# A change to a kernel

A Trainium2 kernel in raw Bass. Each change is traced through the code before it is run; then its result is given, and at the end why.

## The inputs

From the reference program:

~~~python
kernel_name = 'mk_adj_preln_d4_adj_r2_2770e9'
~~~

The reference program's inputs, by name, type and shape:

~~~text
x: float32 [16, 512, 128]
adj: float32 [512, 512]
L0_gnn_alpha_train: float32 [512]
L0_gnn_w: float32 [128, 128]
L0_gnn_d: float32 [128]
L0_gnn_fc_in_w: float32 [128, 128]
L0_gnn_fc_in_b: float32 [128]
L1_gnn_W1: float32 [128, 128]
L1_gnn_b1: float32 [128]
L1_gnn_W2: float32 [128, 128]
L1_gnn_b2: float32 [128]
L2_gnn_W1: float32 [256, 128]
L2_gnn_b1: float32 [256]
L2_gnn_g1: float32 [256]
L2_gnn_be1: float32 [256]
L2_gnn_W2: float32 [128, 256]
L2_gnn_b2: float32 [128]
L2_gnn_g2: float32 [128]
L2_gnn_be2: float32 [128]
L3_gnn_Wg0: float32 [128, 128]
L3_gnn_bg0: float32 [128]
L3_gnn_Wg1: float32 [128, 128]
L3_gnn_bg1: float32 [128]
L3_gnn_Wih: float32 [4, 512, 128]
L3_gnn_Whh: float32 [4, 512, 128]
L3_gnn_bih: float32 [4, 512]
L3_gnn_bhh: float32 [4, 512]
~~~

## The kernel

This version passes the check below. Parts that the changes do not touch are left out, as marked.

~~~python
from contextlib import ExitStack, contextmanager
import numpy as np
import concourse.bass as bass
from concourse import mybir
F32 = mybir.dt.float32
U32 = mybir.dt.uint32
ALU = mybir.AluOpType
ACT = mybir.ActivationFunctionType
AX = mybir.AxisListType
ds = bass.ds
P = 128
NB = 16
N = 512
KB = N // P
D = 128
EULER = 8
DT = 1.0 / EULER
HID2 = 256
LOCAL = 7
LEVELS = 9
NEWTON = 8
BIG = 1e30
FAR = -10.0
TOL = 8.0 * 2.0 ** -24
TIE = 2.0 ** -24
EPS = 1e-5
SKIPS = 4
REFLECTIONS = N - 2
PANEL = P // 2
PANELS = N // PANEL
def turns_of(p):
    k, turns = p * PANEL // P, min(PANEL, REFLECTIONS - p * PANEL) // 2
    if p % 2 == 0 or p == PANELS - 1:
        return [(0, turns, k)]
    return [(0, turns - 1, k), (turns - 1, 1, k + 1)]
def xcol_base(k, b):
    return KB + sum(P * (KB - q) for q in range(k)) - k * P * (KB - k) - (KB - 1 - b)
def reflections(eng, ch, step):
    def panel(p):
        k = p * PANEL // P
        for first, count, kb in turns_of(p):
            if count == 1:
                for s in range(2):
                    step(p, p * PANEL + 2 * first + s, 2 * first + s, s, k, kb)
                continue
            with (ch.loop(count) if ch else eng.Fori(0, count)) as t:
                for s in range(2):
                    step(p, t * 2 + (p * PANEL + s), t * 2 + s, s, k, kb)
    return panel
LSTM_PLAN = [(p, {1: 1, 2: 2, 3: 2, 4: 4}[p], N // p) for p in range(1, SKIPS + 1)]
UNITS = sum(NB // nbt // 2 * p for p, nbt, _ in LSTM_PLAN)
def parts_before(p):
    return sum(NB // nbt // 2 * 4 * (q - 1) for q, nbt, _ in LSTM_PLAN if q < p)
COLS = {}
def _pack(name, n):
    COLS[name] = (sum(c for _, c in COLS.values()), n)
for _name, _n in (("alpha", KB), ("d", 1), ("b1", 1), ("l2b1", 2), ("l2g1", 2), ("l2be1", 2),
                  ("l2b2", 1), ("l2g2", 1), ("l2be2", 1), ("bih", SKIPS * 4), ("bhh", SKIPS * 4)):
    _pack(_name, _n)
NCOLS = sum(c for _, c in COLS.values())
class Chain:
    def __init__(self, eng, sem):
        self.eng, self.sem, self.n = eng, sem, 0
    def go(self, ins):
        ins.then_inc(self.sem, 1)
        self.n += 1
    def step(self, ins):
        self.go(ins)
        self.wait()
    def wait(self):
        if self.n:
            self.eng.wait_ge(self.sem, self.n)
    def restart(self):
        self.wait()
        self.eng.sem_clear(self.sem)
        self.n = 0
    @contextmanager
    def loop(self, count):
        self.restart()
        with self.eng.Fori(0, count) as i:
            yield i
            self.restart()
def build(nc, t, out):
    with ExitStack() as ctx:
        def sb(name, shape, dt=F32):
            return ctx.enter_context(nc.sbuf_tensor(name, shape, dt))
        def sem(name):
            return ctx.enter_context(nc.semaphore(name))
        X = sb("X", [P, NB, KB, D])
        H = sb("H", [P, NB, KB, D])
        C = sb("C", [P, NB * N])
        Ct = C[:, :].rearrange("p (b n) -> p b n", b=NB)
        Cn = C[:, :].rearrange("p (b k d) -> p b k d", b=NB, k=KB)
        WK = sb("WK", [P, 2 * KB, N])
        A = WK[:, 0:KB, :]
        below = WK[:, KB:2 * KB, :]
        adjT = sb("adjT", [P, KB, N])
        ahT = sb("ahT", [P, KB, N])
        eye = sb("eye", [P, KB, N + 1])
        LT = sb("LT", [P, KB, N])
        V = sb("V", [P, KB, N])
        QT = sb("QT", [P, KB, N])
        UT = QT
        U = LT
        ones = sb("ones", [P, P])
# ... lines 106 to 131 left out
        ps = ctx.enter_context(nc.psum_tensor("ps", [P, 8, 512], F32))
        Hf = H[:, :, :, :].rearrange("p b k d -> p (b k d)")
        def big(base, k):
            return base[:, k * KB * N:(k + 1) * KB * N].rearrange("p (k n) -> p k n", k=KB)
        DO, RR, TT, LE = (big(Hf, k) for k in range(4))
        VV, DG_, MM, XT_ = (big(C[:, :], k) for k in range(4))
# ... lines 138 to 144 left out
        RL = WK[:, 2:6, :]
        def lstm_buf(k, n):
            return Hf[:, k * N:(k + n) * N].rearrange("p (s n) -> p s n", s=n)
        gates = [lstm_buf(0, 4), lstm_buf(4, 4)]
        cell, ctanh, hid, ig = (lstm_buf(8 + 2 * k, 2) for k in range(4))
        HT0 = V[:, :, :]
        wcol = {k: cols[:, o:o + n] for k, (o, n) in COLS.items()}
        W = {n: wts[:, k, :] for k, n in enumerate(
            ("fcT", "wT", "W1", "W2", "l2W1a", "l2W1b", "l2W2a", "l2W2b", "Wg0", "Wg1", "M2"))}
        ident = same[:, 0, :]
        WihT = V[:, :, :]
        WhhT = QT[:, :, :]
        names = ("loaded", "lstm_loaded", "stored", "dchain", "achain", "pchain",
                 "ones_ready",
# ... lines 159 to 177 left out
        S = {n: sem(n) for n in names}
        gate_ps = [sem(f"gate_ps{s}") for s in range(2)]
        gate_sb = [sem(f"gate_sb{s}") for s in range(2)]
        cell_ready = [sem(f"cell_ready{s}") for s in range(2)]
        cell_tanh = [sem(f"cell_tanh{s}") for s in range(2)]
        hid_ready = [sem(f"hid_ready{s}") for s in range(2)]
        def row_of(r, jb, w):
            o = (P * jb // w) * w
            return r[:, o:o + w]
        def qt_of(jb, w):
            return row_of(QT[:, jb, :], jb, w)
        def lstm_view(b0, nbt, p, nw, k):
            v = Ct[:, ds(b0, nbt), 0:nw * p]
            if p == 1:
                return v
            return v.rearrange("q b (w s) -> q b w s", s=p)[:, :, :, k]
        al = sb("al", [P, KB])
        lbias = sb("lbias", [P, SKIPS * 4])
        CN = ("D", "z", "rho", "kept", "gone", "zk", "Ds", "ub", "zn", "has", "gap0", "gap", "hg", "f", "neg", "pos",
              "right", "o", "dk", "dn", "lo", "hi", "mu", "fp", "psi", "phi", "D1", "D2", "p12", "a", "b", "cc", "disc",
              "root", "den", "t1", "t2", "zz", "sgn", "mu2")
        def small(name):
            return sm[:, 12 + CN.index(name), :]
        LOADS = 12
        block = ctx.enter_context(nc.Block())
        @block.sync
        def _(sp):
# ... lines 205 to 212 left out
            sp.dma_start(WihT, t["wih"]).then_inc(S["lstm_loaded"], 16)
            sp.dma_start(WhhT, t["whh"]).then_inc(S["lstm_loaded"], 16)
            for b in range(0, NB, 4):
                sp.wait_ge(S["out_ready"], b + 4)
# ... lines 217 to 219 left out
        def _(pe):
            mm = nc.tensor.matmul
            def turn(dst, src):
                return nc.tensor.transpose(dst, src, ident)
            pe.wait_ge(S["loaded"], 16 * LOADS)
            pe.wait_ge(S["ones_ready"], 1)
# ... lines 226 to 234 left out
            mm(ps[:, 4, 0:D], W["wT"], urow[:, 0:D], start=True, stop=True).then_inc(S["m2_ps"], 1)
            def turn_chunk(done, g):
                for q in range(4):
                    if q >= 2 or not isinstance(done, int) or done > 0:
                        pe.wait_ge(S["tr_sb"], done + q - 1)
                    for nb in range(KB):
                        m = turn(ps[:, q % 2, nb * P:(nb + 1) * P], H[:, 4 * g + q, nb, :])
                    m.then_inc(S["tr_ps"], 1)
            pe.wait_ge(S["lt_ready"], 1)
            pe.wait_ge(S["ln_out"], NB)
            for g in range(4):
# ... lines 246 to 249 left out
                for nb in range(KB):
                    for q in range(4):
                        mm(ps[:, 2 + nb, q * D:(q + 1) * D], HT0[:, q, nb * P:(nb + 1) * P], W["fcT"],
                           start=True, stop=False)
                        m = mm(ps[:, 2 + nb, q * D:(q + 1) * D], ones[0:1, :], rows[0:1, 0, :],
                               start=False, stop=True)
                    m.then_inc(S["fc_ps"], 1)
            pe.wait_ge(S["fc_done"], 16)
            with pe.Fori(0, EULER) as s:
                for g in range(4):
                    turn_chunk(s * 16 + 4 * g + 16, g)
                    pe.wait_ge(S["tr_sb"], s * 16 + 4 * g + 20)
                    for nb in range(KB):
                        for mb in range(KB):
                            mm(ps[:, 2 + nb, :], LT[:, mb, nb * P:(nb + 1) * P], H[:, 4 * g:4 * g + 4, mb, :],
                               start=(mb == 0), stop=False, skip_group_check=True)
                        for q in range(4):
                            m = mm(ps[:, 2 + nb, q * D:(q + 1) * D], HT0[:, q, nb * P:(nb + 1) * P],
                                   W["M2"], start=False, stop=(q == 3), skip_group_check=True)
                        m.then_inc(S["eu_ps"], 1)
                    pe.wait_ge(S["eu_done"], s * 16 + 4 * g + 4)
            def row_select(s, k, kb):
                mm(ps[:, 3 - s, k * P:N], selc[:, 1 - s:2 - s].broadcast_to([P, P]), A[:, kb, k * P:N],
                   start=True, stop=False, skip_group_check=True)
            def keep_clock(k, n):
                for _ in range(n if k < KB - 1 else 0):
                    mm(ps[:, 7, k * P:N], ident, eye[:, 0, k * P:N], start=True, stop=True)
            def row_weights(p, i):
                pe.wait_ge(S["stack_ready"], i + (p + 1))
                mm(ps[:, 5, 0:1], MN, stack[:, ds(i + 1, 1)], start=True, stop=True).then_inc(S["cg_ps"], 1)
            def add_row(i, s, k):
                pe.wait_ge(S["cg_ready"], i + 1)
                mm(ps[:, 2 + s, k * P:N], cg[:, 0:1].broadcast_to([P, P]), stack[:, k * P:N],
                   start=False, stop=True, skip_group_check=True).then_inc(S["g_ps"], 1)
            def reflect(p, i, j, s, k, kb):
                for b in range(k, KB):
# ... lines 286 to 290 left out
                    mm(ps[:, 1, k * P:N], xcol[:, b:b + 1].broadcast_to([P, P]), A[:, b, k * P:N],
                       start=(b == k), stop=False, skip_group_check=True)
                if k == KB - 1:
                    row_weights(p, i)
# ... lines 295 to 298 left out
                mm(ps[:, 1, k * P:N], cy[:, 0:1].broadcast_to([P, P]), stack[:, k * P:N],
                   start=False, stop=True, skip_group_check=True).then_inc(S["ay_ps"], 1)
                keep_clock(k, 1)
                pe.wait_ge(S["zeroed"], i + 1)
# ... lines 303 to 308 left out
            mm(ps[:, 2, :], ident[:, 1:2].broadcast_to([P, P]), A[:, 0, :],
               start=True, stop=False, skip_group_check=True)
            panel = reflections(pe, None, reflect)
            for p in range(PANELS):
# ... lines 313 to 438 left out
                    for h in range(2):
                        m = mm(ps[:, 4 * s + h, :], W[("l2W1a", "l2W1b")[h]],
                               Ct[:, ds(2 * i + s, 1), :].rearrange("p o n -> p (o n)"), start=True, stop=True)
                    m.then_inc(S["d_y_ps"], 1)
                for s in range(2):
                    pe.wait_ge(S["d_r_sb"], 4 * i + 2 * s + 2)
                    for h in range(2):
                        m = mm(ps[:, 4 * s + 2, :], W[("l2W2a", "l2W2b")[h]], RL[:, 2 * s + h, :],
                               start=(h == 0), stop=(h == 1))
                    m.then_inc(S["d_o_ps"], 1)
                pe.wait_ge(S["d_o_sb"], 4 * i + 4)
            with pe.Fori(0, NB // 2) as i:
                for s in range(2):
                    pe.wait_ge(S["e_sb"], 2 * i + s + 1)
                    for nb in range(KB):
                        m = turn(ps[:, 4 * s, nb * P:(nb + 1) * P], RL[:, s, nb * P:(nb + 1) * P])
                    m.then_inc(S["e_ps"], 1)
                pe.wait_ge(S["e_done"], 2 * i + 2)
            pe.wait_ge(S["ln_out"], 4 * NB)
            with pe.Fori(0, NB // 2) as i:
                for s in range(2):
                    pe.wait_ge(S["st3"], 2 * i + s + 1)
                    for nb in range(KB):
                        m = mm(ps[:, 4 * s, :], HS[:, s, nb * P:(nb + 1) * P], adjT[:, nb, :],
                               start=(nb == 0), stop=(nb == KB - 1))
                    m.then_inc(S["g_agg_ps"], 1)
                for s in range(2):
                    pe.wait_ge(S["g_agg_sb"], 2 * i + s + 1)
                    for nb in range(KB):
                        c = slice(nb * P, (nb + 1) * P)
                        mm(ps[:, 4 * s + 1, c], RL[:, s, c], W["Wg0"], start=True, stop=False)
                        m = mm(ps[:, 4 * s + 1, c], rsrow[0:1, c], rows[0:1, 2, :], start=False, stop=True)
                    m.then_inc(S["g_h_ps"], 1)
                for s in range(2):
                    pe.wait_ge(S["g_h_sb"], 2 * i + s + 1)
                    for nb in range(KB):
                        m = mm(ps[:, 4 * s + 2, :], HS2[:, s, nb * P:(nb + 1) * P], adjT[:, nb, :],
                               start=(nb == 0), stop=(nb == KB - 1))
                    m.then_inc(S["g_agg2_ps"], 1)
                for s in range(2):
                    pe.wait_ge(S["g_agg2_sb"], 2 * i + s + 1)
                    mm(ps[:, 4 * s + 3, :], W["Wg1"], RL[:, 2 + s, :], start=True, stop=False)
                    mm(ps[:, 4 * s + 3, :], rows[0:1, 3, :], rsrow[0:1, :], start=False,
                       stop=True).then_inc(S["g_t_ps"], 1)
                pe.wait_ge(S["g_t_sb"], 2 * i + 2)
            pe.wait_ge(S["lstm_loaded"], 32)
            base = 0
            for p, nbt, nw in LSTM_PLAN:
                turns = NB // nbt // 2
                M = nbt * nw
                if p > 1:
                    for s in range(2):
                        pe.wait_ge(hid_ready[s], base)
                with pe.Fori(0, turns) as i:
                    for k in range(p):
                        for s in range(2):
                            if p > 1:
                                pe.wait_ge(hid_ready[s], i * p + (base + k))
                            for q in range(4):
                                m = mm(ps[:, 4 * s + q, 0:M], WihT[:, p - 1, q * P:(q + 1) * P],
                                       lstm_view((i * 2 + s) * nbt, nbt, p, nw, k), start=True, stop=(k == 0))
                                if k > 0:
                                    m = mm(ps[:, 4 * s + q, 0:M], WhhT[:, p - 1, q * P:(q + 1) * P],
                                           hid[:, s, 0:M], start=False, stop=True)
                            m.then_inc(gate_ps[s], 1)
                    if p == 1:
                        for s in range(2):
                            pe.wait_ge(hid_ready[s], i + 1)
                base += turns * p
            with pe.Fori(0, NB // 2) as i:
                for s in range(2):
                    pe.wait_ge(S["st4"], 2 * i + s + 1)
                    for nb in range(KB):
                        m = turn(ps[:, 4 * s, nb * P:(nb + 1) * P], HS[:, s, nb * P:(nb + 1) * P])
                    m.then_inc(S["out_ps"], 1)
                pe.wait_ge(S["out_ready"], 2 * i + 2)
        @block.gpsimd
        def _(pool):
            def stage(staged, used):
                with pool.Fori(0, NB // 2) as i:
                    for s in range(2):
                        nc.gpsimd.tensor_copy(HS[:, s, :].rearrange("p (k d) -> p k d", k=KB),
                                              H[:, ds(i * 2 + s, 1), :, :].rearrange("p o k d -> p (o k) d"))\
                            .then_inc(staged, 1)
                    pool.wait_ge(used, i * 2 + 2)
            ch = Chain(pool, S["pchain"])
            go, step = ch.go, ch.step
            g_ = nc.gpsimd
            def reflect(p, i, j, s, k, kb):
                pool.wait_ge(S["s_ready"], i + 1)
                go(g_.tensor_tensor(mark[:], ident[:, ds(j, 1)], ident[:, ds(j + PANEL, 1)], ALU.add))
                go(g_.tensor_copy(selc[:, 1 - s:2 - s], ident[:, ds(i + (2 - kb * P), 1)]))
                step(g_.tensor_copy(ecol[:, k:KB].unsqueeze(2), eye[:, k:KB, ds(i + 1, 1)]))
                step(g_.tensor_scalar(ecol[:, k:KB], ecol[:, k:KB], tsc[:, 7:8], None, ALU.mult))
                step(g_.tensor_tensor(V[:, k:KB, ds(i, 1)], ecol[:, k:KB].unsqueeze(2), xcol[:, k:KB].unsqueeze(2), ALU.add))
                pool.wait_ge(S["ay_ps"], i + 1)
                g_.tensor_copy(A[:, k:KB, ds(i + 1, 1)], zeros[:, k:KB].unsqueeze(2)).then_inc(S["zeroed"], 1)
            panel = reflections(pool, ch, reflect)
            for p in range(PANELS):
                panel(p)
            pool.wait_ge(S["ln_out"], 2 * NB)
            pool.wait_ge(S["ut_sb"], 1)
            stage(S["st1"], S["agg_ps"])
            pool.wait_ge(S["ln_out"], 3 * NB)
            stage(S["st2"], S["c_agg_ps"])
            pool.wait_ge(S["ln_out"], 4 * NB)
            stage(S["st3"], S["g_agg_ps"])
            for s in range(2):
                pool.wait_ge(hid_ready[s], UNITS)
            with pool.Fori(0, NB // 2) as i:
                for s in range(2):
                    nc.gpsimd.tensor_copy(HS[:, s, :], Ct[:, ds(i * 2 + s, 1), :].rearrange("p o n -> p (o n)"))\
                        .then_inc(S["st4"], 1)
                pool.wait_ge(S["out_ps"], i * 2 + 2)
        @block.scalar
        def _(act):
            fn = nc.scalar.activation
            def ln(k):
                act.wait_ge(S["ln_in"], 2 * k + 1)
                fn(lnc[:, 1, :], lnc[:, 0, :], ACT.Sqrt).then_inc(S["ln_root"], 1)
                act.wait_ge(S["ln_in"], 2 * k + 2)
                for b in range(NB):
                    for nb in range(KB):
                        c = b * KB + nb
                        m = fn(H[:, b, nb, :], X[:, b, nb, :], ACT.Relu, bias=lnc[:, 3, c:c + 1],
                               scale=lnc[:, 2, c:c + 1])
                    m.then_inc(S["ln_out"], 1)
            act.wait_ge(S["loaded"], 16 * LOADS)
            fn(al[:], wcol["alpha"], ACT.Sigmoid).then_inc(S["alpha_sig"], 1)
            act.wait_ge(S["pre_sqrt_in"], 1)
            fn(sm[:, 2:4, :], sm[:, 0:2, :], ACT.Sqrt).then_inc(S["pre_sqrt_out"], 1)
            ln(0)
            def copy_turned(done):
                for q in range(4):
                    act.wait_ge(S["tr_ps"], done + q + 1)
                    fn(HT0[:, q, :], ps[:, q % 2, :], ACT.Copy).then_inc(S["tr_sb"], 1)
            for g in range(4):
# ... lines 576 to 579 left out
            def row_weights(i):
                act.wait_ge(S["cg_ps"], i + 1)
                fn(cg[:], ps[:, 5, 0:1], ACT.Copy).then_inc(S["cg_ready"], 1)
# ... lines 583 to 604 left out
            def merge(lv, w):
                with act.Fori(0, NEWTON) as i:
                    act.wait_ge(S["disc_ready"], lv * (NEWTON + 1) + i + 1)
                    fn(small("root"), small("disc"), ACT.Sqrt).then_inc(S["sqrt_ready"], 1)
                act.wait_ge(S["disc_ready"], lv * (NEWTON + 1) + NEWTON + 1)
                fn(small("root"), small("disc"), ACT.Sqrt).then_inc(S["sqrt_ready"], 1)
                act.wait_ge(S["vt_ps"], lv + 1)
                fn(TT[:, :, 0:w], ps[:, 4:8, 0:w], ACT.Copy).then_inc(S["vt_sb"], 1)
                act.wait_ge(S["qn_ps"], lv + 1)
                for jb in range(KB):
                    m = fn(row_of(QT[:, jb, :], jb, w), ps[:, jb, 0:w], ACT.Copy)
                m.then_inc(S["qn_sb"], 1)
# ... lines 617 to 631 left out
                fn(qrow[:], ps[:, 5, :], ACT.Copy).then_inc(S["w_sb"], 1)
            act.wait_ge(S["ut_ps"], 1)
            fn(UT[:, :, :], ps[:, 0:4, :], ACT.Copy).then_inc(S["ut_sb"], 1)
            ln(1)
            with act.Fori(0, NB // 2) as i:
                for s in range(2):
                    act.wait_ge(S["agg_ps"], i * 2 + s + 1)
                    fn(AG[:, s, :], ps[:, 4 * s, :], ACT.Copy).then_inc(S["agg_sb"], 1)
                for s in range(2):
                    act.wait_ge(S["h1_ps"], i * 2 + s + 1)
                    fn(HR[:, s, :], ps[:, 4 * s + 1, :], ACT.Relu, bias=wcol["b1"]).then_inc(S["h1_sb"], 1)
            ln(2)
            with act.Fori(0, NB // 2) as i:
                for s in range(2):
                    act.wait_ge(S["c_agg_ps"], i * 2 + s + 1)
                    fn(Ct[:, ds(i * 2 + s, 1), :].rearrange("p o n -> p (o n)"), ps[:, 4 * s, :], ACT.Copy)\
                        .then_inc(S["c_agg_sb"], 1)
            act.wait_ge(S["bn1_in"], 1)
            fn(bn[:, 4:6], bn[:, 2:4], ACT.Sqrt).then_inc(S["bn1_root"], 1)
            act.wait_ge(S["bn1_in"], 2)
            with act.Fori(0, NB // 2) as i:
                for s in range(2):
                    act.wait_ge(S["d_y_ps"], i * 2 + s + 1)
                    for h in range(2):
                        fn(RL[:, 2 * s + h, :], ps[:, 4 * s + h, :], ACT.Relu, bias=bn[:, 8 + h:9 + h],
                           scale=bn[:, 6 + h:7 + h]).then_inc(S["d_r_sb"], 1)
            act.wait_ge(S["bn2_in"], 1)
            fn(bn[:, 2:3], bn[:, 1:2], ACT.Sqrt).then_inc(S["bn2_root"], 1)
            act.wait_ge(S["bn2_in"], 2)
            with act.Fori(0, NB // 2) as i:
                for s in range(2):
                    fn(RL[:, s, :], H[:, ds(i * 2 + s, 1), :, :].rearrange("p o k d -> p (o k d)"), ACT.Identity,
                       bias=bn[:, 5:6], scale=bn[:, 4:5]).then_inc(S["e_sb"], 1)
                act.wait_ge(S["e_ps"], i * 2 + 2)
            ln(3)
            with act.Fori(0, NB // 2) as i:
                for s in range(2):
                    act.wait_ge(S["g_agg_ps"], i * 2 + s + 1)
                    fn(RL[:, s, :], ps[:, 4 * s, :], ACT.Copy).then_inc(S["g_agg_sb"], 1)
                for s in range(2):
                    act.wait_ge(S["g_h_ps"], i * 2 + s + 1)
                    fn(HS2[:, s, :], ps[:, 4 * s + 1, :], ACT.Relu).then_inc(S["g_h_sb"], 1)
                for s in range(2):
                    act.wait_ge(S["g_agg2_ps"], i * 2 + s + 1)
                    fn(RL[:, 2 + s, :], ps[:, 4 * s + 2, :], ACT.Copy).then_inc(S["g_agg2_sb"], 1)
                for s in range(2):
                    act.wait_ge(S["g_t_ps"], i * 2 + s + 1)
                    fn(Ct[:, ds(i * 2 + s, 1), :].rearrange("p o n -> p (o n)"), ps[:, 4 * s + 3, :], ACT.Relu)\
                        .then_inc(S["g_t_sb"], 1)
            base = 0
            act.wait_ge(S["lstm_bias"], 1)
            for p, nbt, nw in LSTM_PLAN:
                turns, M = NB // nbt // 2, nbt * nw
                with act.Fori(0, turns) as i:
                    for k in range(p):
                        n = i * p + (base + k)
                        for s in range(2):
                            act.wait_ge(gate_ps[s], n + 1)
                            for q in ((0, 2, 3) if k == 0 else range(4)):
                                m = fn(gates[s][:, q, 0:M], ps[:, 4 * s + q, 0:M],
                                       ACT.Tanh if q == 2 else ACT.Sigmoid,
                                       bias=lbias[:, 4 * (p - 1) + q:4 * (p - 1) + q + 1])
                            m.then_inc(gate_sb[s], 1)
                        for s in range(2):
                            act.wait_ge(cell_ready[s], n + 1)
                            fn(ctanh[:, s, 0:M], cell[:, s, 0:M], ACT.Tanh).then_inc(cell_tanh[s], 1)
                base += turns * p
        @block.vector
        def _(dve):
            v = nc.vector
            ch = Chain(dve, S["dchain"])
            go, step = ch.go, ch.step
            tt, ts_, stt = v.tensor_tensor, v.tensor_scalar, v.scalar_tensor_tensor
            def ttr(out, a, b, acc, scale=1.0, init=0.0):
                return v.tensor_tensor_reduce(out=out, in0=a, in1=b, scale=scale, scalar=init, op0=ALU.mult,
                                              op1=ALU.add, accum_out=acc)
            def ln(k):
                for c in range(NB * KB):
                    go(v.bn_stats(lnst[:, c, :], X[:, c // KB, c % KB, :]))
                ch.wait()
                for c in range(NB * KB):
                    go(v.bn_aggr(lnmv[:, c, :], lnst[:, c, :]))
                ch.wait()
                ts_(lnc[:, 0, :], lnmv[:, :, 1], EPS, None, ALU.add).then_inc(S["ln_in"], 1)
                dve.wait_ge(S["ln_root"], k + 1)
                inv_root(lnc[:, 2, :], lnc[:, 0, :], lnc[:, 1, :], lnc[:, 3, :])
                stt(lnc[:, 3, :], lnmv[:, :, 0], -1.0, lnc[:, 2, :], ALU.mult, ALU.mult).then_inc(S["ln_in"], 1)
            def inv_root(dst, x, root, tmp):
                step(v.reciprocal(tmp, root))
                step(tt(tmp, tmp, x, ALU.mult))
                step(tt(tmp, tmp, root, ALU.add))
                step(v.reciprocal(tmp, tmp))
                step(ts_(dst, tmp, 2.0, None, ALU.mult))
            v.memset(ones[:], 1.0).then_inc(S["ones_ready"], 1)
            dve.wait_ge(S["loaded"], 16 * LOADS)
            go(v.tensor_reduce(sm[:, 8, :], A, AX.X, ALU.add))
            go(v.tensor_reduce(sm[:, 9, :], adjT[:, :, :], AX.X, ALU.add))
            for b in range(KB):
                go(ttr(LT[:, b, :], A[:, b, :], eye[:, b, 0:N], sm[:, 10, b:b + 1]))
            ch.wait()
            step(tt(sm[:, 8, :], sm[:, 8, :], sm[:, 9, :], ALU.add))
            deg, has = sm[:, 4, :], sm[:, 5, :]
            step(tt(deg, sm[:, 8, :], sm[:, 10, :], ALU.subtract))
            go(ts_(has, deg, 0.0, None, ALU.is_gt))
            step(ts_(sm[:, 6, :], deg, 0.0, None, ALU.is_le))
            go(tt(sm[:, 0, :], deg, sm[:, 6, :], ALU.add))
            step(ts_(sm[:, 1, :], deg, 1.0, None, ALU.add))
            v.tensor_copy(sm[:, 9, :], deg).then_inc(S["pre_sqrt_in"], 1)
            dve.wait_ge(S["pre_sqrt_out"], 1)
            inv_root(sm[:, 2:4, :], sm[:, 0:2, :], sm[:, 2:4, :], sm[:, 10:12, :])
            dinv, dinv2 = sm[:, 2, :], sm[:, 3, :]
            step(tt(dinv, dinv, has, ALU.mult))
            def diagonal(dst, col):
                for b in range(KB):
                    m = ts_(dst[:, b * P:(b + 1) * P], ident, col[:, b:b + 1], None, ALU.mult)
                return m
            diagonal(qrow, dinv).then_inc(S["pre_diag"], 1)
            diagonal(urow, dinv2).then_inc(S["pre_diag"], 1)
# ... lines 750 to 777 left out
            v.tensor_copy(rsrow[:], ps[:, 0, :]).then_inc(S["lt_ready"], 1)
            tt(lbias[:], wcol["bih"], wcol["bhh"], ALU.add).then_inc(S["lstm_bias"], 1)
            ln(0)
            dve.wait_ge(S["ln_out"], NB)
# ... lines 782 to 804 left out
            def clear_stack():
                go(v.memset(stack, 0.0))
                go(ts_(MN[:, 0:PANEL], ident[:, PANEL:P], -1.0, None, ALU.mult))
                go(ts_(MN[:, PANEL:P], ident[:, 0:PANEL], -1.0, None, ALU.mult))
                ch.wait()
                v.tensor_copy(tsc[:, 13:14], ones[:, 0:1]).then_inc(S["stack_ready"], 1)
            def column_and_norm(s, k):
                for b in range(k, KB):
                    ttr(urow[:, b * P:(b + 1) * P], xr[:, s, b * P:(b + 1) * P], ident, xcol[:, b:b + 1])\
                        .then_inc(S["xcol_ready"], 1)
                ttr(junk[:, k * P:N], xr[:, s, k * P:N], xr[:, s, k * P:N], tsc[:, 0:1], init=1e-33)\
                    .then_inc(S["norm_ready"], 1)
# ... lines 817 to 898 left out
            def merge(lv, w, l):
                cn = {n: small(n) for n in CN}
                def col(n, jb):
                    return cn[n][:, jb:jb + 1]
                def each(f):
                    for jb in range(KB):
                        go(f(jb))
                    ch.wait()
                def op(dst, a, b, o):
                    step(tt(cn[dst], cn[a], cn[b], o))
                def sc(dst, a, s1, o1, s2=None, o2=None):
                    if s2 is None:
                        step(ts_(cn[dst], cn[a], s1, None, o1))
                    else:
                        step(ts_(cn[dst], cn[a], s1, s2, o1, o2))
                def fma(dst, a, s, b, o1=ALU.mult, o2=ALU.add):
                    step(stt(cn[dst], cn[a], s, cn[b], o1, o2))
                def put(dst, mask, src):
                    step(v.copy_predicated(cn[dst], cn[mask].bitcast(U32), cn[src]))
                def op_(dst, a, b, o):
                    return tt(cn[dst], cn[a], cn[b], o)
                def put_(dst, mask, src):
                    return v.copy_predicated(cn[dst], cn[mask].bitcast(U32), cn[src])
                def together(*ops):
                    for f in ops:
                        go(f())
                    ch.wait()
                def to_row(k, name):
                    for jb in range(KB):
                        m = ts_(DG_[:, k, jb * P:(jb + 1) * P], ident, col(name, jb), None, ALU.mult)
                    m.then_inc(S["diag_ready"], 1)
                if w == P:
# ... lines 931 to 940 left out
                    ch.wait()
                else:
                    for jb in range(KB):
                        m = (P * jb // w) * w + w // 2
                        if P * jb < m:
                            go(v.tensor_copy(col("z", jb), QT[:, jb, m - 1:m]))
                        else:
                            go(tt(col("z", jb), QT[:, jb, m:m + 1], srow[:, m:m + 1], ALU.mult))
                        go(v.tensor_copy(col("rho", jb), erow[:, m - 1:m]))
# ... lines 950 to 975 left out
                if w == P:
                    each(lambda jb: tt(MM[:, jb, 0:P], node, ps[:, 1, jb * P:(jb + 1) * P], ALU.mult))
                    each(lambda jb: tt(MM[:, jb, 0:P], MM[:, jb, 0:P], VV[:, 0, 0:P], ALU.add))
                    def poles(jb):
                        return MM[:, jb, 0:P]
                else:
                    def poles(jb):
                        return row_of(ps[:, 1, :], jb, w)
                step(v.tensor_copy(zrow, ps[:, 2, :]))
                step(tt(z2row, zrow, zrow, ALU.mult))
# ... lines 986 to 1012 left out
                def resolvent():
                    each(lambda jb: ts_(RR[:, jb, 0:w], DO[:, jb, 0:w], col("mu", jb), None, ALU.subtract))
                    step(v.reciprocal(RR[:, :, 0:w], RR[:, :, 0:w]))
# ... lines 1016 to 1108 left out
            def blk(x):
                return x.rearrange("p (k n) -> p k n", k=KB)
            lower, upper = DG_[:, 1, :], DG_[:, 2, :]
            step(tt(blk(lower), blk(gram), bl, ALU.mult))
# ... lines 1113 to 1141 left out
                    dve.wait_ge(S["l1_ps"], i * 2 + s + 1)
                    xb = X[:, ds(i * 2 + s, 1), :, :].rearrange("p o k d -> p (o k d)")
                    tt(xb, xb, ps[:, 4 * s + 3, :], ALU.add).then_inc(S["l1_done"], 1)
            dve.wait_ge(S["l1_done"], NB)
            ln(2)
            with dve.Fori(0, NB // 2) as i:
                for s in range(2):
                    dve.wait_ge(S["c_y_ps"], i * 2 + s + 1)
                    for h in range(2):
                        v.bn_stats(stat[:, h, ds(i * 2 + s, 1), :].rearrange("p o n -> p (o n)"), ps[:, 4 * s + 1 + h, :])\
                            .then_inc(S["c_y_seen"], 1)
            dve.wait_ge(S["c_y_seen"], 2 * NB)
            for h in range(2):
                go(v.bn_aggr(bn[:, 10 + 2 * h:12 + 2 * h], stat[:, h].rearrange("p b n -> p (b n)")))
            ch.wait()
            mean = bn[:, 10:14].rearrange("p (h n) -> p h n", h=2)[:, :, 0]
            var = bn[:, 10:14].rearrange("p (h n) -> p h n", h=2)[:, :, 1]
            ts_(bn[:, 2:4], var, EPS, None, ALU.add).then_inc(S["bn1_in"], 1)
            dve.wait_ge(S["bn1_root"], 1)
            inv_root(bn[:, 6:8], bn[:, 2:4], bn[:, 4:6], bn[:, 0:2])
            step(tt(bn[:, 6:8], bn[:, 6:8], wcol["l2g1"], ALU.mult))
            step(tt(bn[:, 8:10], mean, wcol["l2b1"], ALU.add))
            step(tt(bn[:, 8:10], wcol["l2b1"], bn[:, 8:10], ALU.subtract))
            step(tt(bn[:, 8:10], bn[:, 8:10], bn[:, 6:8], ALU.mult))
            tt(bn[:, 8:10], bn[:, 8:10], wcol["l2be1"], ALU.add).then_inc(S["bn1_in"], 1)
            with dve.Fori(0, NB // 2) as i:
                for s in range(2):
                    dve.wait_ge(S["d_o_ps"], i * 2 + s + 1)
                    v.bn_stats(stat[:, 0, ds(i * 2 + s, 1), :].rearrange("p o n -> p (o n)"), ps[:, 4 * s + 2, :])\
                        .then_inc(S["d_o_sb"], 1)
                    v.tensor_copy(H[:, ds(i * 2 + s, 1), :, :].rearrange("p o k d -> p (o k d)"), ps[:, 4 * s + 2, :])\
                        .then_inc(S["d_o_sb"], 1)
            dve.wait_ge(S["d_o_sb"], 2 * NB)
            step(v.bn_aggr(bn[:, 10:12], stat[:, 0].rearrange("p b n -> p (b n)")))
            ts_(bn[:, 1:2], bn[:, 11:12], EPS, None, ALU.add).then_inc(S["bn2_in"], 1)
            dve.wait_ge(S["bn2_root"], 1)
            inv_root(bn[:, 4:5], bn[:, 1:2], bn[:, 2:3], bn[:, 3:4])
            step(tt(bn[:, 4:5], bn[:, 4:5], wcol["l2g2"], ALU.mult))
            step(tt(bn[:, 5:6], bn[:, 10:11], wcol["l2b2"], ALU.add))
            step(tt(bn[:, 5:6], wcol["l2b2"], bn[:, 5:6], ALU.subtract))
            step(tt(bn[:, 5:6], bn[:, 5:6], bn[:, 4:5], ALU.mult))
            tt(bn[:, 5:6], bn[:, 5:6], wcol["l2be2"], ALU.add).then_inc(S["bn2_in"], 1)
            with dve.Fori(0, NB // 2) as i:
                for s in range(2):
                    dve.wait_ge(S["e_ps"], i * 2 + s + 1)
                    xb = X[:, ds(i * 2 + s, 1), :, :].rearrange("p o k d -> p (o k d)")
                    tt(xb, xb, ps[:, 4 * s, :], ALU.add).then_inc(S["e_done"], 1)
            dve.wait_ge(S["e_done"], NB)
            ln(3)
            dve.wait_ge(S["g_t_sb"], NB)
            base = 0
            for p, nbt, nw in LSTM_PLAN:
                turns, M = NB // nbt // 2, nbt * nw
                with dve.Fori(0, turns) as i:
                    for k in range(p):
                        n = i * p + (base + k)
                        for s in range(2):
                            gi, gf, gg, g_o = (gates[s][:, q, 0:M] for q in range(4))
                            ce, tmp = cell[:, s, 0:M], ig[:, s, 0:M]
                            dve.wait_ge(gate_sb[s], n + 1)
                            if k == 0:
                                tt(ce, gi, gg, ALU.mult).then_inc(cell_ready[s], 1)
                            else:
                                tt(tmp, gi, gg, ALU.mult).then_inc(S["cell_parts"], 1)
                                tt(ce, gf, ce, ALU.mult).then_inc(S["cell_parts"], 1)
                                dve.wait_ge(S["cell_parts"], parts_before(p) + i * (4 * (p - 1)) + 4 * (k - 1) + 2 * s + 2)
                                tt(ce, ce, tmp, ALU.add).then_inc(cell_ready[s], 1)
                        for s in range(2):
                            dve.wait_ge(cell_tanh[s], n + 1)
                            if k < p - 1:
                                tt(hid[:, s, 0:M], gates[s][:, 3, 0:M], ctanh[:, s, 0:M], ALU.mult)\
                                    .then_inc(hid_ready[s], 1)
                            else:
                                tt(lstm_view((i * 2 + s) * nbt, nbt, p, nw, k),
                                   gates[s][:, 3, 0:M].rearrange("q (b w) -> q b w", b=nbt),
                                   ctanh[:, s, 0:M].rearrange("q (b w) -> q b w", b=nbt), ALU.mult)\
                                    .then_inc(hid_ready[s], 1)
                base += turns * p
            with dve.Fori(0, NB // 2) as i:
                for s in range(2):
                    dve.wait_ge(S["out_ps"], i * 2 + s + 1)
                    xb = X[:, ds(i * 2 + s, 1), :, :].rearrange("p o k d -> p (o k d)")
                    tt(xb, xb, ps[:, 4 * s, :], ALU.add).then_inc(S["out_ready"], 1)
def kernel(**inputs):
    import numpy as _np
    import concourse.bacc as _bacc
    from concourse import mybir as _mybir
    from concourse.bass_utils import run_bass_kernel_spmd as _run
    a = {k: _np.asarray(x) for k, x in inputs.items()}
    def blocks(m):
        return _np.ascontiguousarray(m.reshape(KB, P, -1).transpose(1, 0, 2))
    def col(x):
        return x.reshape(-1, P).T
    idx = _np.arange(N)
    r = _np.arange(P)
    one = _np.float32
    arrays = {
        "x": a["x"].reshape(NB, KB, P, D).transpose(2, 0, 1, 3),
        "adj": blocks(a["adj"]), "adjT": blocks(a["adj"].T),
        "eye": blocks(_np.eye(N, N + 1, dtype=one)),
        "below": blocks((idx[:, None] > idx[None]).astype(one)),
        "same": _np.stack([(r[:, None] >> k == r[None] >> k) for k in range(LOCAL + 1)], 1).astype(one),
        "middle": _np.broadcast_to(_np.stack([((_np.arange(P + 1) - 1) % (2 << k) == (1 << k) - 1) & (_np.arange(P + 1) > 0)
                                              for k in range(LOCAL)]).astype(one), (P, LOCAL, P + 1)),
        "cols": _np.concatenate([col(a[n]) for n in ("L0_gnn_alpha_train", "L0_gnn_d", "L1_gnn_b1", "L2_gnn_b1",
                                                     "L2_gnn_g1", "L2_gnn_be1", "L2_gnn_b2", "L2_gnn_g2", "L2_gnn_be2",
                                                     "L3_gnn_bih", "L3_gnn_bhh")], 1),
        "wts": _np.stack([a["L0_gnn_fc_in_w"].T, a["L0_gnn_w"].T, a["L1_gnn_W1"], a["L1_gnn_W2"],
                          a["L2_gnn_W1"][:P].T, a["L2_gnn_W1"][P:].T, a["L2_gnn_W2"][:, :P].T,
                          a["L2_gnn_W2"][:, P:].T, a["L3_gnn_Wg0"], a["L3_gnn_Wg1"]], 1),
        "rows": _np.broadcast_to(_np.stack([a["L0_gnn_fc_in_b"], a["L1_gnn_b2"], a["L3_gnn_bg0"], a["L3_gnn_bg1"]]),
                                 (P, 4, D)),
        "wih": a["L3_gnn_Wih"].transpose(2, 0, 1), "whh": a["L3_gnn_Whh"].transpose(2, 0, 1),
    }
    nc = _bacc.Bacc("TRN2", target_bir_lowering=False, num_devices=1)
    t = {}
    for k in arrays:
        arrays[k] = _np.ascontiguousarray(arrays[k])
        t[k] = nc.dram_tensor("in_" + k, arrays[k].shape, _mybir.dt.from_np(arrays[k].dtype), kind="ExternalInput").ap()
    o = nc.dram_tensor("out_x", (P, NB, KB, D), _mybir.dt.float32, kind="ExternalOutput").ap()
    build(nc, t, o)
    res = _run(nc, [{"in_" + k: arrays[k] for k in arrays}], core_ids=[0])
    y = res.results[0]["out_x"]
    return _np.ascontiguousarray(y.transpose(1, 2, 0, 3).reshape(NB, N, D))
~~~

## The check

Each version is built for the chip and then run in the instruction-level simulator with its race detector on. The run must end, and the outputs must be finite and agree with the reference within bounds. A version can fail by a data race, a semaphore race, a deadlock, NaN or inf, wrong values, a read of memory that it has not written, or a refusal by the build. The simulator fills memory that was never written with NaN and refuses most reads of bytes that still belong to an earlier tile.

## Change 1, to the kernel above

~~~diff
--- before.py
+++ after.py
@@ -49,6 +49,12 @@
     return panel
 LSTM_PLAN = [(p, {1: 1, 2: 2, 3: 2, 4: 4}[p], N // p) for p in range(1, SKIPS + 1)]
 UNITS = sum(NB // nbt // 2 * p for p, nbt, _ in LSTM_PLAN)
+def gate_order(k):
+    return (0, 2, 3) if k == 0 else (0, 2, 1, 3)
+def gates_upto(k):
+    return 0 if k == 0 else 4 * k - 1
+def gates_before(p):
+    return sum(NB // nbt // 2 * gates_upto(q) for q, nbt, _ in LSTM_PLAN if q < p)
 def parts_before(p):
     return sum(NB // nbt // 2 * 4 * (q - 1) for q, nbt, _ in LSTM_PLAN if q < p)
 COLS = {}
@@ -489,21 +495,23 @@
                 if p > 1:
                     for s in range(2):
                         pe.wait_ge(hid_ready[s], base)
-                with pe.Fori(0, turns) as i:
+                for i in range(turns):
                     for k in range(p):
+                        n = i * p + (base + k)
+                        done = i * gates_upto(p) + (gates_before(p) + gates_upto(k))
                         for s in range(2):
-                            if p > 1:
-                                pe.wait_ge(hid_ready[s], i * p + (base + k))
-                            for q in range(4):
+                            if done > 0:
+                                pe.wait_ge(gate_sb[s], done)
+                            for q in gate_order(k):
                                 m = mm(ps[:, 4 * s + q, 0:M], WihT[:, p - 1, q * P:(q + 1) * P],
                                        lstm_view((i * 2 + s) * nbt, nbt, p, nw, k), start=True, stop=(k == 0))
-                                if k > 0:
-                                    m = mm(ps[:, 4 * s + q, 0:M], WhhT[:, p - 1, q * P:(q + 1) * P],
-                                           hid[:, s, 0:M], start=False, stop=True)
-                            m.then_inc(gate_ps[s], 1)
-                    if p == 1:
-                        for s in range(2):
-                            pe.wait_ge(hid_ready[s], i + 1)
+                                if k == 0:
+                                    m.then_inc(gate_ps[s], 1)
+                            if k > 0:
+                                pe.wait_ge(hid_ready[s], n)
+                                for q in gate_order(k):
+                                    mm(ps[:, 4 * s + q, 0:M], WhhT[:, p - 1, q * P:(q + 1) * P],
+                                       hid[:, s, 0:M], start=False, stop=True).then_inc(gate_ps[s], 1)
                 base += turns * p
             with pe.Fori(0, NB // 2) as i:
                 for s in range(2):
@@ -682,17 +690,17 @@
             act.wait_ge(S["lstm_bias"], 1)
             for p, nbt, nw in LSTM_PLAN:
                 turns, M = NB // nbt // 2, nbt * nw
-                with act.Fori(0, turns) as i:
+                for i in range(turns):
                     for k in range(p):
                         n = i * p + (base + k)
+                        done = i * gates_upto(p) + (gates_before(p) + gates_upto(k))
                         for s in range(2):
-                            act.wait_ge(gate_ps[s], n + 1)
-                            for q in ((0, 2, 3) if k == 0 else range(4)):
-                                m = fn(gates[s][:, q, 0:M], ps[:, 4 * s + q, 0:M],
-                                       ACT.Tanh if q == 2 else ACT.Sigmoid,
-                                       bias=lbias[:, 4 * (p - 1) + q:4 * (p - 1) + q + 1])
-                            m.then_inc(gate_sb[s], 1)
-                        for s in range(2):
+                            for j, q in enumerate(gate_order(k)):
+                                act.wait_ge(gate_ps[s], done + (j + 1))
+                                if k == 0 and q == 3:
+                                    act.wait_ge(hid_ready[s], n)
+                                fn(gates[s][:, q, 0:M], ps[:, 4 * s + q, 0:M], ACT.Tanh if q == 2 else ACT.Sigmoid,
+                                   bias=lbias[:, 4 * (p - 1) + q:4 * (p - 1) + q + 1]).then_inc(gate_sb[s], 1)
                             act.wait_ge(cell_ready[s], n + 1)
                             fn(ctanh[:, s, 0:M], cell[:, s, 0:M], ACT.Tanh).then_inc(cell_tanh[s], 1)
                 base += turns * p
@@ -1192,28 +1200,29 @@
             base = 0
             for p, nbt, nw in LSTM_PLAN:
                 turns, M = NB // nbt // 2, nbt * nw
-                with dve.Fori(0, turns) as i:
+                for i in range(turns):
                     for k in range(p):
                         n = i * p + (base + k)
+                        done = i * gates_upto(p) + (gates_before(p) + gates_upto(k))
                         for s in range(2):
                             gi, gf, gg, g_o = (gates[s][:, q, 0:M] for q in range(4))
                             ce, tmp = cell[:, s, 0:M], ig[:, s, 0:M]
-                            dve.wait_ge(gate_sb[s], n + 1)
+                            dve.wait_ge(gate_sb[s], done + 2)
                             if k == 0:
                                 tt(ce, gi, gg, ALU.mult).then_inc(cell_ready[s], 1)
+                                dve.wait_ge(gate_sb[s], done + 3)
                             else:
                                 tt(tmp, gi, gg, ALU.mult).then_inc(S["cell_parts"], 1)
+                                dve.wait_ge(gate_sb[s], done + 3)
                                 tt(ce, gf, ce, ALU.mult).then_inc(S["cell_parts"], 1)
                                 dve.wait_ge(S["cell_parts"], parts_before(p) + i * (4 * (p - 1)) + 4 * (k - 1) + 2 * s + 2)
                                 tt(ce, ce, tmp, ALU.add).then_inc(cell_ready[s], 1)
-                        for s in range(2):
+                                dve.wait_ge(gate_sb[s], done + 4)
                             dve.wait_ge(cell_tanh[s], n + 1)
                             if k < p - 1:
-                                tt(hid[:, s, 0:M], gates[s][:, 3, 0:M], ctanh[:, s, 0:M], ALU.mult)\
-                                    .then_inc(hid_ready[s], 1)
+                                tt(hid[:, s, 0:M], g_o, ctanh[:, s, 0:M], ALU.mult).then_inc(hid_ready[s], 1)
                             else:
-                                tt(lstm_view((i * 2 + s) * nbt, nbt, p, nw, k),
-                                   gates[s][:, 3, 0:M].rearrange("q (b w) -> q b w", b=nbt),
+                                tt(lstm_view((i * 2 + s) * nbt, nbt, p, nw, k), g_o.rearrange("q (b w) -> q b w", b=nbt),
                                    ctanh[:, s, 0:M].rearrange("q (b w) -> q b w", b=nbt), ALU.mult)\
                                     .then_inc(hid_ready[s], 1)
                 base += turns * p
~~~

### Trace

1. The hunks, in order.
   - Module level: adds `gate_order`, `gates_upto` and `gates_before`, pure Python counts.
   - PE LSTM loop: unrolled. The `hid_ready` waits at k=0 and at the end of p=1 go, `pe.wait_ge(gate_sb[s], done)` comes. For k>0 all Wih matmuls precede all Whh matmuls, and `gate_ps[s]` rises once per gate. Banks 4s+q, buffers `Ct`, `hid`, `WihT`, `WhhT`.
   - ACT loop: unrolled, with one wait and one increment per gate. A `hid_ready[s]` wait is added before gate 3 at k=0, and tanh joins the same s pass. Buffers `gates`, `cell`, `ctanh`.
   - DVE loop: unrolled, the two s passes merged, finer waits on `gate_sb[s]`. Buffers `cell`, `ig`, `hid`, `Ct`.

2. Counts. LSTM_PLAN gives (1,1,512), (2,2,256), (3,2,170), (4,4,128), so turns are 8, 4, 4, 2 and M is 512, 512, 340, 512. Gates per turn are `gates_upto(p)` = 3, 7, 11, 15. `gates_before` is 0, 24, 52, 96, and the final total is 126. PE increments `gate_ps[s]` 3 times at k=0 (on Wih) and 4 times at k>0 (on Whh). ACT increments `gate_sb[s]` over the same `gate_order(k)`. For p=3, i=2, k=1: done = 22+52+3 = 77, which is 52 gates before, two turns of 11, and one k=0 step of 3. For the last step, p=4, i=1, k=3: done = 15+96+11 = 122, and the step ends at 126. All three engines compute the same `done`.

3. Does each wait name the right gate? Order at k=0 is (0,2,3): done+2 means i and g are ready, done+3 means o. At k>0 the order is (0,2,1,3): done+2 covers i and g, done+3 covers f, done+4 covers o. DVE reads gi and gg after done+2. It reads gf after done+3 for k>0, and `g_o` after done+3 at k=0 or done+4 otherwise. Every read has its wait.

4. PSUM reuse. Can PE overwrite a bank ACT is still reading? Every step with done > 0 begins with `pe.wait_ge(gate_sb[s], done)`, so all earlier ACT reads of banks 4s to 4s+3 have completed. That replaces both removed waits. For p=1, i=1 the wait is 3; for p=2, i=0 it is 24. At p=1, i=0 no wait is issued, but the earlier graph loop ended each turn with `pe.wait_ge(S["g_t_sb"], 2 * i + 2)`, whose ACT reads are the last on those banks. Within a step ACT reads bank 4s+q only after done+j+1, the increment on the matmul that finishes that bank, while PE goes on in other banks. The Trainium skill's PSUM page asks for separation by bank and quadrant; distinct banks satisfy it.

5. Accumulation. At k>0 four groups are open together: Wih with start=True, stop=False into banks 4s+0, 2, 1, 3, then Whh with start=False, stop=True on the identical slices. Does one start clear another's bits? The PSUM page states that the clearing covers just the bank holding the output, so each of the four banks keeps its own. M of 512 fp32 fills exactly one bank. The values are the former sum in the former order per bank.

6. `hid`. PE reads it after `pe.wait_ge(hid_ready[s], n)`. DVE increments `hid_ready[s]` once per step per s, so n means step n-1 has been written; p=2, i=0, k=1 gives n = 8+0+1 = 9. Overwriting: DVE writes `hid` at k>0 after gate_sb done+4, which follows all four Whh matmuls of that step. At a following k=0 it waits on a larger done count, which covers the last reads. Closed both ways.

7. `Ct` in place. At the last k DVE writes column p-1 of the group's batches, after all gates of that step, hence after their Wih reads. Other turns and the other s use other batches. At a change of p the waits `pe.wait_ge(hid_ready[s], base)` remain for both s, so p=2 starts after 8 finished steps, p=3 after 16, p=4 after 28. `ds` takes Python integers here, as in the single-turn branch of `reflections`. The operand shapes are unchanged.

8. `gates[s]` on ACT. Could ACT overwrite a gate before DVE has read it? ACT reaches step n for this s only after waiting `cell_ready[s]` at n, from step n-1. That increment sits on the multiply of gi and gg at k=0. At k>0 it sits on the add that follows the `cell_parts` wait, so reads of gates 0, 2 and 1 have ended. Gate 3 is read later, by the hid multiply. At k>0 ACT's wait on `gate_ps` follows PE's wait for `hid_ready[s]` at n. At k=0 PE no longer has that link, and the new `act.wait_ge(hid_ready[s], n)` before q=3 supplies it. In p=1, i=1 it waits for 1, which covers step 0's read of `g_o`.

9. `ctanh`, `cell` and `ig`. Tanh of step n overwrites `ctanh` after the same `hid_ready` orderings, so the old read has finished. DVE rewrites `cell` after `cell_tanh[s]` of the earlier step, so ACT's read is over. That also orders DVE's own earlier write of `cell` and its read of `ig`, through `cell_ready`, ACT and `cell_tanh`. The Vector page warns that DRAIN does not make a same-engine read-after-write safe; tmp and the product in `ce` meet the add through the `cell_parts` wait.

10. `cell_parts` count. Increments come as two for s=0, then two for s=1 per k>0 step, unchanged by the merge. For p=3, i=0, k=1, s=0, parts_before(3) = 16, so the wait is 18: the two just made. For s=1 it is 20. Agreement holds.

11. Deadlock. DVE at s=0 now waits for tanh of s=0 before starting s=1; ACT performs that tanh before the gates of s=1. ACT at k>0 emits all four gates before waiting on `cell_ready`, and DVE needs only the first three to raise it. At k=0 DVE raises `cell_ready` after two gates. PE at step n, s=0 needs `hid_ready[0]` at n, which DVE raises before any s=1 work of step n-1; PE's s=1 matmuls for step n-1 were already issued before that. ACT's k=0 wait at n needs only work of step n-1. No cycle is present.

12. Semaphore origin. `gate_ps` is raised by PE only, `gate_sb` by ACT only, and `hid_ready`, `cell_ready` and `cell_parts` by DVE only. No clear touches them. A count is thus met by one engine's ordered increments. The first `act.wait_ge(hid_ready[s], 0)` is a wait already satisfied; raw Bass loops commonly issue such a wait at index 0.

13. Hand-over. Pool waits `hid_ready[s]` at UNITS = 8+8+12+8 = 36, the final count, then stages `HS`. PE's closing transposes wait on `st4`, hence after the last ACT reads of PSUM. The first writes into `gates` (over H) still follow PE's chain from `st3`.

14. Weighing. Every removed wait has a replacement and no fault was found. The riskiest access is ACT's write of gate 3 at k=0 while DVE may still read the old one, closed by `act.wait_ge(hid_ready[s], n)`; next is PE's reuse of banks, closed by `pe.wait_ge(gate_sb[s], done)`. The remaining doubt is a builder rule about several open groups or a zero wait, for which nothing here speaks. The forecast is that the version passes.

Verdict before the run: it passes the check (chance of passing: 91 in 100).

### Result

The version passed the check. It also gave the right result on a Trainium2 chip.

## Why change 1 passed

A near version failed with a data race:

~~~text
PsumBankConflict: PSUM bank conflict (core 0): Activation READ(ps) and the earlier PE WRITE(ps) both use PSUM bank 0, partitions 0-31, and nothing orders them: the earlier instruction is PE instruction #8396 and engine Activation is only synchronized with PE instructions through #8390.
Prior Instruction I-1851 :  PE Matmult out=[dt.float32@ps_set:[[4096, 128], [1, 512]]] in=[dt.float32@C_set:R[PE_tmp_1849][[8192, 128], [1, 512]], dt.float32@V_set:[[2048, 128], [1, 128]]] start_tensor_calc=True stop_tensor_calc=True tile_size=(128, 128) tile_position=(0, 0)  update:S[gate_ps0]++1
[cut]
~~~

From that version to this one:

~~~diff
--- before.py
+++ after.py
@@ -496,10 +496,10 @@
                     for s in range(2):
                         pe.wait_ge(hid_ready[s], base)
-                with pe.Fori(0, turns) as i:
+                for i in range(turns):
                     for k in range(p):
                         n = i * p + (base + k)
                         done = i * gates_upto(p) + (gates_before(p) + gates_upto(k))
                         for s in range(2):
-                            if base + k > 0:
+                            if done > 0:
                                 pe.wait_ge(gate_sb[s], done)
                             for q in gate_order(k):
@@ -691,5 +691,5 @@
             for p, nbt, nw in LSTM_PLAN:
                 turns, M = NB // nbt // 2, nbt * nw
-                with act.Fori(0, turns) as i:
+                for i in range(turns):
                     for k in range(p):
                         n = i * p + (base + k)
@@ -1201,5 +1201,5 @@
             for p, nbt, nw in LSTM_PLAN:
                 turns, M = NB // nbt // 2, nbt * nw
-                with dve.Fori(0, turns) as i:
+                for i in range(turns):
                     for k in range(p):
                         n = i * p + (base + k)
~~~

The place most easily broken is PE's reuse of PSUM banks. In p=1 there is only k=0, so no `hid_ready` wait remains on PE inside the turns, and the old end-of-turn wait is gone. What holds is `pe.wait_ge(gate_sb[s], done)` under `if done > 0`. With Python `i`, p=1 has done = 3*i: turn 0 skips the wait, and turn 1 waits for 3, that is, for all three ACT reads of turn 0.

The near version guarded it with `if base + k > 0`. In p=1 base and k are both 0, so every turn skipped the wait. The message shows a PE Matmult with both start and stop True, 512 columns, reading `V_set` (WihT) and updating `gate_ps0`, into bank 0. It meets an Activation READ, and ACT is synchronized with PE only through #8390, before #8396. A p=1 turn issues six matmuls, three gates for each of two s, and #8396 is six after #8390: this fits turn i+1's input-gate write against turn i's read.

The rule comes from the message and from the Trainium skill's PSUM page: two engines on one bank and quadrant must be ordered. Unrolling made `done > 0` decidable per turn. Gate 3 in SBUF is kept by `act.wait_ge(hid_ready[s], n)`; its removal is not run.

The trace in hindsight. The forecast was right. Step 4 decided it: PE waits for done before reusing the banks, and only the first p=1 turn goes without, covered by the `g_t_sb` wait. Recounting gives turns 8, 4, 4, 2, `gates_before` 0, 24, 52, 96, final count 126, UNITS 36, and `cell_parts` waits 18 and 20, all as written. Step 12 rested on a guess, "raw Bass loops commonly issue such a wait at index 0", which no printed line shows; the pass settles that the wait at 0 is accepted, and with it the doubt about several open groups. The ranking in step 14 put gate 3 ahead of bank reuse; the near run broke on the bank reuse.

To carry over. When a cross-engine wait is made conditional so that only the first trip skips it, check that the condition includes the loop index: `base + k > 0` is false on every turn of p=1, while `done > 0` is false only on the first.
